# A change to a kernel

A Trainium2 kernel in raw Bass. Each change is traced through the code before it is run; then its result is given, and at the end why.

## The inputs

From the reference program:

~~~python
kernel_name = 'mk_flamingo_gated_d1_seqx_r8_8a0301'
~~~

The reference program's inputs, by name, type and shape:

~~~text
x: float32 [128, 64, 128]
ctx_1024: float32 [128, 64, 128]
g_xattn: float32 [1]
g_ffn: float32 [1]
L0_xattn_W_q: float32 [128, 128]
L0_xattn_b_q: float32 [128]
L0_xattn_W_k: float32 [128, 128]
L0_xattn_b_k: float32 [128]
L0_xattn_W_v: float32 [128, 128]
L0_xattn_b_v: float32 [128]
L0_xattn_W_o: float32 [128, 128]
L0_xattn_b_o: float32 [128]
L0_ffn_w_red: float32 [128, 16]
L0_ffn_wg: float32 [8, 16]
L0_ffn_W1: float32 [8, 128, 256]
L0_ffn_b1: float32 [8, 256]
L0_ffn_W2: float32 [8, 256, 128]
L0_ffn_b2: float32 [8, 128]
~~~

## The kernel

This version passes the check below. Parts that the changes do not touch are left out, as marked.

~~~python
from contextlib import ExitStack
import concourse.bass as bass
from concourse import mybir
ALU = mybir.AluOpType
ACT = mybir.ActivationFunctionType
F32 = mybir.dt.float32
BF16 = mybir.dt.bfloat16
U32 = mybir.dt.uint32
I32 = mybir.dt.int32
AX_X = mybir.AxisListType.X
P = 128
D = 128
H = 16
DK = D // H
S = 64
B = 128
N = B * S
CU = 4
CT = CU * P
NC = N // CT
NU = N // P
RT = 4
HI = H // RT
EPS = 1e-5
ISC = float(DK) ** -0.5
# ... lines 26 to 31 left out
NX = NE + 1
DX = D + NX
R_MEAN, R_RSTD, R_GATE, R_ID = DX - 1, DX, DX + 1, DX + 2
ROWS = N + P
NB = 16
LAG1, LAG2, LAGV, LAGO = 4, 10, 11, 12
# ... lines 38 to 42 left out
SLOTS = NU + LAGO
# ... lines 44 to 50 left out
def gated_block(nc, x, ctx_in, g_xattn, g_ffn, W_q, b_q, W_k, b_k, W_v, b_v, W_o, b_o, w_red, wg, W1, b1, W2, b2, out):
    es = ExitStack()
    with es:
        def sb(name, shape, dt=F32):
            return es.enter_context(nc.sbuf_tensor(name, shape, dt))
        def pb(name, shape, dt=F32):
            return es.enter_context(nc.psum_tensor(name, shape, dt))
        def sem(name):
            return es.enter_context(nc.semaphore(name))
        x_t = x.rearrange("(t two) s d -> (two s) t d", two=2)
        c_t = ctx_in.rearrange("(t two) s d -> (two s) t d", two=2)
        out_rows = out.rearrange("b s d -> (b s) d")
        records = nc.dram_tensor("records", [NE * ROWS + P, RW], F32, kind="Internal").ap()
        b2_parts = nc.dram_tensor("b2_parts", [3, NE * D], BF16, kind="Internal").ap()
        ident = sb("ident", [P, P])
        wq, wk = sb("wq", [P, D]), sb("wk", [P, D])
        wv = sb("wv", [P, 2, S])
        wqp, wkp = sb("wqp", [P, D]), sb("wkp", [P, D])
        brow, browp = sb("brow", [1, 2, D]), sb("browp", [1, 2, D])
        one, warm = sb("one", [1, 1]), sb("warm", [1, 1])
        b16 = sb("b16", [P, 2])
        bvc, bvb = sb("bvc", [P, 1]), sb("bvb", [P, D])
        bo, tgbo = sb("bo", [P, D]), sb("tgbo", [P, D])
        gx, tg, gf, tgf = (sb(n, [P, 1]) for n in ("gx", "tg", "gf", "tgf"))
# ... lines 75 to 81 stand in the diff
        par, bkp, upar = sb("par", [P, 2]), sb("bkp", [P, 2]), sb("upar", [P, CU, 2])
        mhalf = sb("mhalf", [P, CU])
        wred, wredT = sb("wred", [P, GD]), sb("wredT", [GD, P])
        wgs, wgn, wg2 = (sb(n, [NE, GD]) for n in ("wgs", "wgn", "wg2"))
        wgT = sb("wgT", [GD, NE])
        nrm = sb("nrm", [NE, 4])
        wmean = sb("wmean", [GD, 2])
        wc = sb("wc", [P, 32])
        w1 = sb("w1", [P, NE, HID])
        w2 = sb("w2", [P, NE, HH, D])
        w1l = sb("w1l", [P, NE, HID])
        bw = sb("bw", [P, 8])
        bhl = sb("bhl", [P, 3, 8], BF16)
        br = sb("br", [P, 2, 8])
        b2s = sb("b2s", [P, NE, D], BF16)
        pick = sb("pick", [P, P], BF16)
        tri, ones = sb("tri", [P, P], BF16), sb("ones", [P, P], BF16)
        XR = sb("XR", [P, NU, RW])
# ... lines 100 to 103 left out
        ve, rstd = sb("ve", [P, CU]), sb("rstd", [P, CU])
        std = [sb(f"std{i}", [P, CU]) for i in range(3)]
        gsq = [sb(f"gsq{i}", [P, CU]) for i in range(2)]
        gve, dev2, bmean = sb("gve", [P, CU]), sb("dev2", [P, D]), sb("bmean", [P, 2])
        xn = sb("xn", [P, CU, D])
        xT = [sb(f"xT{i}", [P, CT]) for i in range(2)]
        cT, xwT = sb("cT", [P, CT]), sb("xwT", [P, P])
        Qf = sb("Qf", [P, CT])
        qb = [sb(f"qb{i}", [P, CT], BF16) for i in range(2)]
        kb = sb("kb", [P, CT], BF16)
        kT = [sb(f"kT{i}", [P, CU, 2, 2, S]) for i in range(3)]
        Kd = [sb(f"Kd{i}", [P, HI, CT], BF16) for i in range(2)]
        Qd = [sb(f"Qd{i}", [P, 2, CT]) for i in range(3)]
        V = [sb(f"V{i}", [P, CU, H, 32]) for i in range(3)]
        mx = [sb(f"mx{i}", [P, RT, P // RT]) for i in range(2)]
# ... lines 119 to 125 stand in the diff
        oh = sb("oh", [P, NU, NE], BF16)
        pos = sb("pos", [P, NU], U32)
        gn = max(b - a for a, b in GROUPS)
        ex, ey, ky = (sb(n, [P, gn, NE]) for n in ("ex", "ey", "ky"))
        col = sb("col", [P, 6, gn])
        blank = sb("blank", [P, RW])
        eid, row = sb("eid", [P, NT], I32), sb("row", [P, NT], I32)
        tile_i, tile_no = sb("tile_i", [P, T1], I32), sb("tile_no", [P, T1])
        cmpt = sb("cmpt", [P, T1, NE])
        rowf, rsum = sb("rowf", [P, T1]), sb("rsum", [P, T1])
        tl = sb("tl", [P, 10, NE])
        ti = sb("ti", [P, 2, NE], I32)
        edge = sb("edge", [P, NE + 1])
        bpos = sb("bpos", [P, NE], I32)
        rr = [sb(f"rr{i}", [P, RW]) for i in range(NB)]
        fo = [sb(f"fo{i}", [P, D]) for i in range(NB)]
        fx = [sb(f"fx{i}", [P, D]) for i in range(2)]
        fxT = [sb(f"fxT{i}", [P, P]) for i in range(2)]
        w1s = [sb(f"w1s{i}", [P, HID]) for i in range(2)]
        fgT = [sb(f"fgT{i}", [P, HH, P]) for i in range(2)]
        sc = pb("sc", [P, RT, 512])
        pv = pb("pv", [P, 512])
        m0, m1, m2 = (pb(n, [P, 512]) for n in ("m0", "m1", "m2"))
        x_in = [sem(f"x_in{i}") for i in range(3)]
        c_in = [sem(f"c_in{i}") for i in range(2)]
        qk_in, w_in = sem("qk_in"), sem("w_in")
# ... lines 152 to 158 stand in the diff
        bhl_ok = sem("bhl_ok")
        chain = sem("chain")
        st_ok, mv_ok, ve_ok, rstd_ok, xn_ok, xb_ok = (
            sem(n) for n in ("st_ok", "mv_ok", "ve_ok", "rstd_ok", "xn_ok", "xb_ok"))
        xT_ps, cT_ps, xT_sb, cT_sb = (sem(n) for n in ("xT_ps", "cT_ps", "xT_sb", "cT_sb"))
        q_ps, k_ps, v_ps = (sem(n) for n in ("q_ps", "k_ps", "v_ps"))
        qb_ok, qf_ok, kb_ok, kT_ok, v_ok = (sem(n) for n in ("qb_ok", "qf_ok", "kb_ok", "kT_ok", "v_ok"))
        kd_in = [sem(f"kd_in{i}") for i in range(2)]
        qd_in = [sem(f"qd_in{i}") for i in range(3)]
# ... lines 168 to 174 stand in the diff
            sem(n) for n in ("wt_ps", "wt_ok", "woc_ps", "wox_ok", "std_ok", "peak_ok", "lead_ok"))
        diff_ok, ex_ok, oh_ok, cnt_ps, cnt_rd, pos_ok, gate_ok = (
            sem(n) for n in ("diff_ok", "ex_ok", "oh_ok", "cnt_ps", "cnt_rd", "pos_ok", "gate_ok"))
        rec_out, rec_late, fill_out, blank_out = (sem(n) for n in ("rec_out", "rec_late", "fill_out", "blank_out"))
        eid_ok, row_ok, bpos_ok = sem("eid_ok"), sem("row_ok"), sem("bpos_ok")
        r_in = [sem(f"r_in{i}") for i in range(NB)]
        scat = [sem(f"scat{i}") for i in range(NB)]
        f_xn, f_tr, f_xT, f_h, f_w, f_gT, f_o, f_out = (
            sem(n) for n in ("f_xn", "f_tr", "f_xT", "f_h", "f_w", "f_gT", "f_o", "f_out"))
        NQK, NWI, NWE = 4, 9, 1 + NE
        def pv_turn(k):
            return k - LAGV + 1
        def block_of(t, b):
            return slice(32 * t, 32 * t + 32), slice(S * b, S * b + S)
        def tokens(n, b):
            u = n % CU
            return slice(P * u + S * b, P * u + S * b + S)
        peak_at, lead_at, pick_at, count_at, place_at, gate_at = (
            {route_slots(g)[i]: g for g in range(LAST)} for i in range(6))
        gate_done_at = {k + (g < LAST - 1): g for k, g in gate_at.items()}
        sends = {8: (0, 4), 9: (3, 1), 10: (3, 1), 11: (3, 1), 12: (3, 1), 13: (3, 1), 14: (3, 1), 15: (8, 0), 16: (4, 4),
                 17: (4, 4), 18: (1, 7)}
        last_count = m0[:, 2 * P:2 * P + (GROUPS[LAST][1] - GROUPS[LAST][0] + 1) * NE]
        def first_of_four(i):
            return (i if i < T1 else i - T1) % 4 == 0
        def four(i):
            return range(i, min(i + 4, T1 if i < T1 else NT))
        block = es.enter_context(nc.Block())
        @block.sync
        def _(sp):
# ... lines 205 to 211 left out
            for p in range(2):
                sp.dma_start(wv[:, p, :].rearrange("k (h d) -> k h d", d=DK),
                             W_v.rearrange("k (h p d) -> p k h d", p=2, d=DK)[p]).then_inc(w_in, 16)
            sp.dma_start(wox[:, 0:D], W_o).then_inc(w_in, 16)
            sp.dma_start(gx[:, :], g_xattn.rearrange("(o n) -> o n", o=1).to_broadcast([P, 1])).then_inc(w_in, 16)
            sp.dma_start(gf[:, :], g_ffn.rearrange("(o n) -> o n", o=1).to_broadcast([P, 1])).then_inc(w_in, 16)
            sp.dma_start(bvc[:, :], b_v.rearrange("(n o) -> n o", o=1)).then_inc(w_in, 16)
            sp.dma_start(bo[:, :], b_o.rearrange("(o n) -> o n", o=1).to_broadcast([P, D])).then_inc(w_in, 16)
# ... lines 220 to 224 left out
            def weights(s):
                for e in range(2 * s - 2, 2 * s):
                    if 1 <= s < 5:
                        sp.dma_start(w1[:, e], W1[e]).then_inc(w1_in, 16)
                        sp.dma_start(w1l[:, e], W1[e, D - 1:D, :].to_broadcast([P, HID])).then_inc(w1_in, 16)
# ... lines 230 to 251 left out
            for s in range(NC):
# ... lines 253 to 259 left out
                for i in range(HI):
                    sp.dma_start(Kd[s % 2][i::HI, i, :], kb[i::HI, :]).then_inc(kd_in[s % 2], 16)
# ... lines 262 to 266 left out
                for i in range(HI):
                    sp.dma_start(Qd[s % 3][i::HI, i // 2, :], Qf[i::HI, :]).then_inc(qd_in[s % 3], 16)
# ... lines 269 to 272 left out
            def record(i):
# ... lines 274 to 276 left out
                if first_of_four(i):
                    row_of.update(zip(four(i), nc.values_load_multi_w_load_instructions(
                        row[0:1, four(i).start:four(i).stop], (mybir.EngineType.SP,), min_val=0, max_val=NE * ROWS,
                        skip_runtime_bounds_check_because="a count of rows, cut at the blank block's first")[1]))
# ... lines 281 to 293 left out
            sp.wait_ge(rec_late, 16 * (NU - EARLY))
# ... lines 295 to 300 left out
        def _(pool):
# ... lines 302 to 307 left out
            def deviation(c):
# ... lines 309 to 317 left out
                nc.gpsimd.tensor_tensor(std[c % 3][:, :], ve[:, :], rstd[:, :], ALU.mult).then_inc(std_ok, 1)
            def with_bias(c):
# ... lines 320 to 323 left out
                nc.gpsimd.tensor_tensor(X[:, CU * c:CU * c + CU, :], XC[c % 3][:, :, :],
                                        tgbo[:, :].rearrange("p (o d) -> p o d", o=1).to_broadcast([P, CU, D]),
                                        ALU.add).then_inc(xb_ok, 1)
            def norm(c):
                deviation(c)
                pool.wait_ge(xT_ps, c)
                for u in range(CU):
                    i = nc.gpsimd.tensor_scalar(xn[:, u, :], XC[c % 3][:, u, :], mv[c % 2][:, u, 0:1], rstd[:, u:u + 1],
                                                ALU.subtract, ALU.mult)
                i.then_inc(xn_ok, 1)
                with_bias(c)
            def gate_norm(c):
# ... lines 336 to 338 left out
                nc.gpsimd.tensor_scalar(gve[:, :], gsq[c % 2][:, :], 1.0 / D, EPS, ALU.mult, ALU.add).then_inc(gve_ok, 1)
# ... lines 340 to 345 left out
            def send(first, last):
                for u in range(first, last):
# ... lines 348 to 353 left out
            nc.gpsimd.memset(V[0][:, :, :, :], 0.0).then_inc(zero_p, 1)
            nc.gpsimd.memset(V[1][:, :, :, :], 0.0).then_inc(zero_p, 1)
# ... lines 356 to 359 left out
            nc.gpsimd.memset(V[2][:, :, :, :], 0.0).then_inc(zero_p, 1)
# ... lines 361 to 363 left out
            def constants():
# ... lines 365 to 374 left out
                nc.gpsimd.iota(pos[:, :].bitcast(I32), pattern=[[P, NU]], base=0, channel_multiplier=1).then_inc(pstep, 1)
# ... lines 376 to 384 left out
            def spread(c):
# ... lines 386 to 390 left out
                nc.gpsimd.tensor_tensor(MD[c % 2][:, :, :],
                                        mS[c % 2][:, :].rearrange("p (o t) -> p o t", o=1).to_broadcast([P, 2, P]),
                                        imask[:, :].rearrange("p (i o) -> p i o", o=1).to_broadcast([P, 2, P]),
                                        ALU.mult).then_inc(md_ok, 1)
# ... lines 395 to 420 left out
        def _(act):
# ... lines 422 to 428 left out
            def permuted(w, wp):
                nc.scalar.activation(wp[:, :].rearrange("p (t d i) -> p t d i", t=RT, d=DK),
                                     w[:, :].rearrange("p (t i d) -> p t d i", t=RT, d=DK), ACT.Copy).then_inc(perm_ok, 1)
            def permuted_biases():
                for i in range(2):
                    b_ = nc.scalar.activation(browp[:, i, :].rearrange("o (t d i) -> o t d i", t=RT, d=DK),
                                              brow[:, i, :].rearrange("o (t i d) -> o t d i", t=RT, d=DK), ACT.Copy)
                b_.then_inc(brow_ok, 1)
# ... lines 437 to 453 left out
            def squares(n):
                c, u = n // CU, n % CU
                act.wait_ge(x1_ok, n + 1)
# ... lines 457 to 473 left out
            def turned_weights():
                act.wait_ge(wt_ps, 1)
                nc.scalar.activation(wt[:, :, :].rearrange("p a c -> p (a c)"), pv[:, P:3 * P], ACT.Copy).then_inc(wt_ok, 1)
            def output_logits():
                act.wait_ge(woc_ps, 1)
                nc.scalar.activation(clog[:, :], pv[:, NX:2 * NX], ACT.Copy)
                nc.scalar.activation(wox[:, D:DX], pv[:, 0:NX], ACT.Copy).then_inc(wox_ok, 1)
# ... lines 481 to 485 left out
            def keys(s):
                act.wait_ge(k_ps, s + 1)
                if s >= 1:
                    act.wait_ge(kd_in[(s - 1) % 2], 16 * HI * ((s - 1) // 2 + 1))
# ... lines 490 to 496 left out
                i.then_inc(kT_ok, 1)
            def f_turned(k):
                act.wait_ge(f_tr, k + 1)
                if k >= 2:
                    act.wait_ge(f_h, k - 1)
                nc.scalar.activation(fxT[k % 2][:, :], sc[:, k % 2, 0:P], ACT.Copy).then_inc(f_xT, 1)
            def f_gelu(i):
                act.wait_ge(f_h, i + 1)
                if i >= 2:
                    act.wait_ge(f_o, i - 1)
                nc.scalar.activation(fgT[i % 2][:, :, :].rearrange("p m t -> p (m t)"), sc[:, 2 + i % 2, 0:HID],
                                     ACT.Gelu).then_inc(f_gT, 1)
            for k in range(SLOTS):
                s, j = k // CU, k % CU
                n = k - LAG2
                if 0 <= n < NU:
                    act.wait_ge(s2_ps, n + 1)
                    act.wait_ge(mxa_ok, min(k - LAG1 + 1, NU))
                    if n >= 2:
                        act.wait_ge(pv_ps, pv_turn(n - 2 + LAGV))
                    pt = PT[n % 2][:, :, :].rearrange("p (t i) q -> p t (i q)", t=RT)
                    nc.scalar.activation(pt[:, 0:2], sc[:, 0:2, 256:512], ACT.Exp)
                    act.wait_ge(mx_ok, min(k - LAG1 + 1, NU))
                    nc.scalar.activation(pt[:, 2:4], sc[:, 2:4, 256:512], ACT.Exp).then_inc(pt_ok, 1)
                if k == 7:
                    gate_weights_end()
                if k == 0:
                    turned_context(0)
                    permuted(wq, wqp)
                    permuted_biases()
                    bias_columns()
                    keys(0)
                if j == 0 and s < NC:
                    act.wait_ge(xT_ps, s + 1)
                    if s >= 2:
                        act.wait_ge(xw_ps, s - 1)
                    nc.scalar.activation(xT[s % 2][:, :], m0[:, :], ACT.Copy).then_inc(xT_sb, 1)
                if k == 0:
                    keys_turned(0)
                    act.wait_ge(w_in, 16 * NWI)
                    nc.scalar.activation(tg[:, :], gx[:, :], ACT.Tanh)
                    nc.scalar.activation(tgf[:, :], gf[:, :], ACT.Tanh).then_inc(tg_ok, 1)
                if j == 0 and 1 <= s < NC:
                    turned_context(s)
                if j == 1 and 1 <= s < NC:
                    keys(s)
                    keys_turned(s)
                if j == 2 and s < NC:
                    act.wait_ge(q_ps, s + 1)
                    if s >= 2:
                        act.wait_ge(s1_ps, CU * (s - 1))
                    nc.scalar.activation(qb[s % 2][:, :], m0[:, :], ACT.Identity, bias=b16[:, 0:1], scale=ISC).then_inc(qb_ok, 1)
                    if s >= 1:
                        act.wait_ge(qd_in[(s - 1) % 3], 16 * HI * ((s - 1) // 3 + 1))
                    nc.scalar.activation(Qf[:, :], m0[:, :], ACT.Identity, bias=b16[:, 0:1], scale=ISC).then_inc(qf_ok, 1)
                if j == 3 and s < NC:
                    act.wait_ge(v_ps, s + 1)
                    if s < 3:
                        act.wait_ge(zero_p, s + 1)
                    else:
                        act.wait_ge(pv_ps, pv_turn(CU * (s - 3) + CU - 1 + LAGV))
                    for p in range(2):
                        r = slice(S * p, S * p + S)
                        i = nc.scalar.activation(V[s % 3][r, :, :, DK * p:DK * p + DK].rearrange("p u h d -> p (u h) d"),
                                                 m1[r, :].rearrange("p (a d) -> p a d", d=DK), ACT.Copy)
                    i.then_inc(v_ok, 1)
                if j == 0 and 2 <= s < NC + 2:
                    act.wait_ge(mT_ps, s - 1)
                    if s >= 4:
                        act.wait_ge(md_ok, s - 3)
                    nc.scalar.activation(mS[s % 2][:, :], m2[:, 0:P], ACT.Copy, scale=-1.0).then_inc(mS_ok, 1)
                if j == 3 and 1 <= s < NC + 1:
                    act.wait_ge(xw_ps, s)
                    if s >= 2:
                        act.wait_ge(xwt_ps, s - 1)
                    nc.scalar.activation(xwT[:, :], m2[:, P:2 * P], ACT.Copy).then_inc(xwT_ok, 1)
                if k == 5:
                    reduced_weights()
                if k == 6:
                    turned_weights()
# ... lines 577 to 585 left out
                    f_turned(k - SLOTS + 2)
                if k == SLOTS - 1:
                    f_gelu(0)
            for k in range(2, NT + 1):
                if k < NT:
                    f_turned(k)
                if k == 2:
                    squares(NU - 1)
                f_gelu(k - 1)
                if k == 7:
                    gate_tanh(LAST)
        @block.vector
        def _(dve):
            vc = [0]
            def link(i):
# ... lines 601 to 609 stand in the diff
            nc.vector.memset(mx[0][:, :, :], 0.0)
            nc.vector.memset(mx[1][:, :, :], 0.0)
            nc.vector.memset(nrm[:, 3:4], 0.5)
            nc.vector.memset(wc[:, NX:32], 0.0)
            nc.vector.memset(wc[:, NE:NX], 1.0 / D)
            for i in range(2):
                nc.vector.memset(fx[i][:, D - 1:D], 1.0)
            nc.vector.memset(Qd[0][:, :, :], 0.0).then_inc(zero_v, 1)
            def stat(n):
                c, u = n // CU, n % CU
                if u == 0:
                    dve.wait_ge(x_in[c % 3], 16 * (c // 3 + 1))
                if c >= 1:
                    dve.wait_ge(mv_ok, n - CU + 1)
                nc.vector.bn_stats(st[:, u, :], XC[c % 3][:, u, :]).then_inc(st_ok, 1)
            def stat_sum(n):
                c, u = n // CU, n % CU
                dve.wait_ge(st_ok, n + 1)
                if c >= 2 and u == 0:
                    dve.wait_ge(xn_ok, c - 1)
                    dve.wait_ge(std_ok, c - 1)
                nc.vector.bn_aggr(mv[c % 2][:, u, :], st[:, u, :]).then_inc(mv_ok, 1)
                if u == CU - 1:
                    dve.wait_ge(mv_ok, n + 1)
                    if c >= 1:
                        dve.wait_ge(std_ok, c)
                    nc.vector.tensor_scalar_add(ve[:, :], mv[c % 2][:, :, 1], EPS).then_inc(ve_ok, 1)
            def norm(c):
# ... lines 638 to 640 left out
                for u in range(CU):
                    i = nc.vector.tensor_scalar(xn[:, u, :], XC[c % 3][:, u, :], mv[c % 2][:, u, 0:1], rstd[:, u:u + 1],
                                                ALU.subtract, ALU.mult)
                i.then_inc(xn_ok, 1)
            for n in range(CU):
                stat(n)
            for n in range(CU):
                stat_sum(n)
            nc.vector.memset(Kd[1][:, :, :].bitcast(U32), 0).then_inc(zero_v, 1)
            norm(0)
            for n in range(CU, 2 * CU):
                stat(n)
            for n in range(CU, 2 * CU):
                stat_sum(n)
            dve.wait_ge(w_in, 16 * NWI)
            nc.vector.tensor_copy(bvb[:, :], bvc[:, 0:1].to_broadcast([P, D])).then_inc(bvb_ok, 1)
            link(nc.vector.tensor_tensor(wg2[:, :], wgs[:, :], wgs[:, :], ALU.mult))
# ... lines 658 to 660 left out
            def bias_row():
                dve.wait_ge(bvo_ps, 1)
                link(nc.vector.tensor_tensor(tgbo[:, :], m2[:, 128:128 + D], bo[:, :], ALU.add))
                dve.wait_ge(tg_ok, 1)
                link(nc.vector.tensor_scalar(tgbo[:, :], tgbo[:, :], tg[:, 0:1], None, ALU.mult))
                link(nc.vector.tensor_reduce(bmean[:, 0:1], tgbo[:, :], AX_X, ALU.add))
                nc.vector.tensor_scalar_mul(bmean[:, 1:2], bmean[:, 0:1], 1.0 / D).then_inc(tgbo_ok, 1)
            def make_masks():
                with nc.allow_low_precision("zeros and ones"):
                    nc.vector.tensor_reduce(imask[:, :], ident[:, :].rearrange("p (a i l) -> p i a l", i=2, l=2),
                                            mybir.AxisListType.XY, ALU.add).then_inc(imask_ok, 1)
                link(nc.vector.tensor_reduce(usum[:, :].rearrange("p (a o) -> p a o", o=1),
                                             ident[:, :].rearrange("p (t a i) -> p a t i", t=RT, i=HI),
                                             mybir.AxisListType.XY, ALU.add))
                dve.wait_ge(par_ok, 1)
                link(nc.vector.tensor_tensor(upar[:, :, :], usum[:, 0:CU].rearrange("p (u o) -> p u o", o=1).to_broadcast([P, CU, 2]),
                                             par[:, :].rearrange("p (o l) -> p o l", o=1).to_broadcast([P, CU, 2]), ALU.mult))
# ... lines 678 to 683 stand in the diff
                link(nc.vector.reciprocal(nrm[:, 0:1], nrm[:, 2:3]))
                nc.vector.tensor_scalar(wgn[:, :], wgs[:, :], nrm[:, 0:1], None, ALU.mult).then_inc(wgn_ok, 1)
            def x_logits(c):
                dve.wait_ge(xwt_ps, c + 1)
                dve.wait_ge(mS_ok, c + 1)
                dve.wait_ge(std_ok, c + 1)
                nc.vector.tensor_tensor(XR[:, CU * c:CU * c + CU, D:D + NE],
                                        m2[:, 2 * P:3 * P].rearrange("p (u r) -> p u r", u=CU)[:, :, 0:NE],
                                        std[c % 3][:, :].rearrange("p (u o) -> p u o", o=1).to_broadcast([P, CU, NE]),
                                        ALU.mult).then_inc(lgx_ok, 1)
            def split_biases():
                dve.wait_ge(we_in, 16)
                link(nc.vector.tensor_copy(bhl[:, 0, :], bw[:, :]))
                link(nc.vector.tensor_tensor(br[:, 0, :], bw[:, :], bhl[:, 0, :], ALU.subtract))
                link(nc.vector.tensor_copy(bhl[:, 1, :], br[:, 0, :]))
                link(nc.vector.tensor_tensor(br[:, 1, :], br[:, 0, :], bhl[:, 1, :], ALU.subtract))
                nc.vector.tensor_copy(bhl[:, 2, :], br[:, 1, :]).then_inc(bhl_ok, 1)
            def wide(ap, m):
                return ap.rearrange("p (u o) -> p u o", o=1).to_broadcast([P, m, NE])
            def per_expert(ap, m):
                return ap.rearrange("p (o e) -> p o e", o=1).to_broadcast([P, m, NE])
            def route_peak(g):
# ... lines 706 to 708 left out
                dve.wait_ge(x1_ok, l)
                link(nc.vector.tensor_tensor(e_, XR[:, f:l, D:D + NE], per_expert(clog[:, 0:NE], m), ALU.add))
                nc.vector.tensor_reduce(c_[:, 0], e_, AX_X, ALU.max).then_inc(peak_ok, 1)
            def route_lead(g):
# ... lines 713 to 716 left out
                nc.vector.scalar_tensor_tensor(out=k_, in0=e_, scalar=0.0, in1=per_expert(rank[:, :], m), op0=ALU.is_equal,
                                               op1=ALU.mult).then_inc(lead_ok, 1)
# ... lines 719 to 732 left out
            def route_place(g):
# ... lines 734 to 737 left out
                link(nc.vector.tensor_tensor(k_, k_, oh[:, f:l, :], ALU.mult))
# ... lines 739 to 741 left out
                nc.vector.tensor_tensor(e_, e_, XR[:, f:l, R_RSTD:R_RSTD + 1].to_broadcast([P, m, NE]), ALU.mult).then_inc(diff_ok, 1)
            def route_gate(g):
# ... lines 744 to 747 left out
                if g == LAST:
                    e_, k_ = ey[:, 0:m, :], ky[:, 0:m, :]
                    link(nc.vector.tensor_scalar(k_, e_, -1.0, 1.0, ALU.mult, ALU.add))
                    link(nc.vector.reciprocal(k_, k_))
                    link(nc.vector.scalar_tensor_tensor(out=e_, in0=e_, scalar=1.0, in1=k_, op0=ALU.add, op1=ALU.mult))
                link(nc.vector.tensor_reduce(c_[:, 3], ey[:, 0:m, :], AX_X, ALU.add))
                link(nc.vector.reciprocal(c_[:, 4], c_[:, 3]))
                nc.vector.tensor_scalar(XR[:, f:l, R_GATE], c_[:, 4], tgf[:, 0:1], None, ALU.mult).then_inc(gate_ok, 1)
# ... lines 756 to 765 left out
            def tile_experts(first, count, ends):
                cm = cmpt[:, 0:count, :]
                link(nc.vector.tensor_tensor(cm, ends.rearrange("p (o e) -> p o e", o=1).to_broadcast([P, count, NE]),
                                             tile_no[:, 0:count].rearrange("p (t o) -> p t o", o=1).to_broadcast([P, count, NE]),
# ... lines 770 to 772 left out
            def tile_rows(first, count, jumps, shift):
                cm = cmpt[:, 0:count, :]
                link(nc.vector.tensor_tensor(cm, cm, jumps.rearrange("p (o e) -> p o e", o=1).to_broadcast([P, count, NE]),
                                             ALU.mult))
                link(nc.vector.tensor_scalar(rowf[:, 0:count], tile_no[:, 0:count], float(P), shift, ALU.mult, ALU.add))
# ... lines 778 to 781 left out
            def whole_tiles(part):
# ... lines 783 to 790 left out
                if part == 2:
                    nc.vector.memset(edge[:, 0:1], 0.0)
                    link(nc.vector.tensor_scalar_min(edge[:, 1:NE + 1], tl[:, 2, :], float(T1)))
                    link(nc.vector.tensor_scalar(tl[:, 4, :], tl[:, 0, :], float(-P), float(ROWS), ALU.mult, ALU.add))
# ... lines 795 to 799 left out
            def rest_tiles(part):
# ... lines 801 to 813 left out
                if part == 4:
                    nc.vector.memset(tl[:, 9, NE - 1:NE], float(NE * ROWS))
                    link(nc.vector.tensor_scalar(tl[:, 9, 0:NE - 1], tl[:, 9, 0:NE - 1], float(P), float(ROWS), ALU.mult, ALU.add))
                    link(nc.vector.tensor_scalar(tl[:, 4, 0:1], tl[:, 5, 0:1], float(P), None, ALU.mult))
# ... lines 818 to 821 left out
            def f_norm(i):
# ... lines 823 to 826 left out
                nc.vector.tensor_scalar(fx[p][:, 0:D - 1], rr[q][:, 0:D - 1], rr[q][:, R_MEAN:R_MEAN + 1], rr[q][:, R_RSTD:R_RSTD + 1],
                                        ALU.subtract, ALU.mult).then_inc(f_xn, 1)
            e_of = {}
            def f_weights(i):
                if first_of_four(i):
                    dve.wait_ge(eid_ok, 1 if i < T1 else 2)
                    e_of.update(zip(four(i), nc.values_load_multi_w_load_instructions(
                        eid[0:1, four(i).start:four(i).stop], (mybir.EngineType.DVE,), min_val=0, max_val=NE - 1,
                        skip_runtime_bounds_check_because="a count of experts, cut at the last one")[1]))
                if i == 0:
                    dve.wait_ge(bs_in, 32)
                if i >= 2:
                    dve.wait_ge(f_h, i - 1)
                nc.vector.tensor_copy(w1s[i % 2][:, :], w1[:, bass.ds(e_of.pop(i), 1), :].rearrange("p o h -> p (o h)")
                                      ).then_inc(f_w, 1)
            for k in range(SLOTS):
                s, j = k // CU, k % CU
                n = k - LAG1
                if 0 <= n < NU:
                    c, u = n // CU, n % CU
                    dve.wait_ge(s1_ps, n + 1)
                    if c >= 2 and u == 0:
                        dve.wait_ge(mT_ps, c - 1)
                    for t, done in ((0, mxa_ok), (2, mx_ok)):
                        nc.vector.tensor_reduce(mx[c % 2][:, t:t + 2, HI * u:HI * u + HI],
                                                sc[:, t:t + 2, 0:256].rearrange("p t (i k) -> p t i k", i=HI),
                                                AX_X, ALU.max).then_inc(done, 1)
# ... lines 854 to 860 stand in the diff
                    dve.wait_ge(xb_ok, n // CU + 1)
                    dve.wait_ge(lgx_ok, n // CU + 1)
                    nc.vector.scalar_tensor_tensor(out=XR[:, n, 0:DX], in0=pv[:, 2 * P:2 * P + DX], scalar=tg[:, 0:1], in1=XR[:, n, 0:DX],
# ... lines 864 to 877 stand in the diff
                if k == 2:
                    bias_row()
                if 5 <= k < 7:
                    i = nc.vector.memset(Qd[2][:, k - 5, :], 0.0)
                    if k == 6:
# ... lines 883 to 888 stand in the diff
                    route_peak(peak_at[k])
                if k in lead_at:
                    route_lead(lead_at[k])
                if k in pick_at:
                    route_pick(pick_at[k])
                if k in count_at:
                    route_count(count_at[k], m0)
                if k in place_at:
                    route_place(place_at[k])
                listed = route_slots(LISTED)[3]
                for part, at in enumerate((listed, listed + 1, listed + 5, listed + 6, listed + 7)):
                    if k == at:
                        whole_tiles(part)
                if k in (SLOTS - 4, SLOTS - 3):
                    f_weights(k - SLOTS + 4)
                if k >= SLOTS - 3:
                    f_norm(k - SLOTS + 3)
            def f_end(i):
# ... lines 907 to 910 left out
                nc.vector.scalar_tensor_tensor(out=fo[q][:, :], in0=(m0, m1)[i % 2][:, 0:D], scalar=rr[q][:, R_GATE:R_GATE + 1],
                                               in1=rr[q][:, 0:D], op0=ALU.mult, op1=ALU.add).then_inc(f_out, 1)
# ... lines 913 to 932 left out
        def _(pe):
            def setup_attention():
                pe.wait_ge(brow_ok, 1)
# ... lines 936 to 939 left out
            def setup_out():
                pe.wait_ge(bvb_ok, 1)
                pe.wait_ge(b16_ok, 1)
                nc.tensor.matmul(m2[:, 128:128 + D], bvb[:, :], wox[:, 0:D], start=True, stop=True).then_inc(bvo_ps, 1)
# ... lines 944 to 949 left out
            def setup_turn():
                nc.tensor.transpose(pv[:, P:2 * P], wox[:, 0:D], ident[:, :])
                nc.tensor.transpose(pv[:, 2 * P:3 * P], tgbo[:, :], ident[:, :]).then_inc(wt_ps, 1)
            def setup_logits():
                pe.wait_ge(wt_ok, 1)
                pe.wait_ge(wc_ok, 1)
                for a in range(2):
                    i = nc.tensor.matmul(pv[:, NX * a:NX * a + NX], wt[:, a, :], wc[:, 0:NX], start=True, stop=True,
                                         skip_group_check=True)
# ... lines 959 to 962 left out
            def scores2(n):
                c, u = n // CU, n % CU
                for t in range(RT):
                    r = slice(32 * t, 32 * t + 32)
                    nc.tensor.matmul(sc[:, t, 256:512].rearrange("p (b i q) -> p i b q", b=2, i=2),
                                     usel[r, u, :, :].rearrange("r l k -> r (l k)"),
                                     MD[c % 2][r, :, :].rearrange("r i (b q) -> r i b q", b=2),
                                     start=True, stop=False, skip_group_check=True)
                for b in range(2):
                    for t in range(RT):
                        r = slice(32 * t, 32 * t + 32)
                        m = nc.tensor.matmul(sc[:, t, 256 + P * b:256 + P * b + P].rearrange("p (i q) -> p i q", i=2),
                                             kT[c % 3][r, u, b, :, :].rearrange("r l k -> r (l k)"),
                                             Qd[c % 3][r, :, tokens(n, b)], start=False, stop=True, skip_group_check=True)
                m.then_inc(s2_ps, 1)
            def scores1(n):
                c = n // CU
                for t in range(RT):
                    for b in range(2):
                        r, o = block_of(t, b)
                        m = nc.tensor.matmul(sc[o, t, 0:256].rearrange("p (i k) -> p i k", i=HI),
                                             qb[c % 2][r, tokens(n, b)], Kd[c % 2][r, :, tokens(n, b)],
                                             start=True, stop=True, skip_group_check=True)
                m.then_inc(s1_ps, 1)
            def peaks(k):
                n = k - LAG1
                if 0 <= n < NU:
                    c = n // CU
                    if n % CU == 0:
                        pe.wait_ge(qb_ok, c + 1)
                        pe.wait_ge(kd_in[c % 2], 16 * HI * (c // 2 + 1))
# ... lines 994 to 996 left out
            def scores(k):
                n = k - LAG2
                if 0 <= n < NU:
                    c = n // CU
                    if n % CU == 0:
                        pe.wait_ge(md_ok, c + 1)
                        pe.wait_ge(kT_ok, c + 1)
                        pe.wait_ge(qd_in[c % 3], 16 * HI * (c // 3 + 1))
                    if n == 0:
                        pe.wait_ge(sel_ok, 1)
                        pe.wait_ge(wc_ok, 1)
                    else:
                        pe.wait_ge(pt_ok, n)
                    pe.wait_ge(mx_ok, min(k - LAG1, NU))
                    scores2(n)
            def count(g, o):
                f, l = GROUPS[g]
                m = l - f
                pe.wait_ge(oh_ok, g + 1)
                nc.tensor.matmul(o[:, 0:m * NE], tri[:, :], oh[:, f:l, :].rearrange("p u e -> p (u e)"), start=True, stop=False,
                                 skip_group_check=True)
                for u in range(m):
                    i = nc.tensor.matmul(o[:, (u + 1) * NE:(m + 1) * NE].rearrange("p (w e) -> p w e", e=NE), ones[:, :],
                                         oh[:, f + u:f + u + 1, :].to_broadcast([P, m - u, NE]), start=False, stop=(u == m - 1),
                                         skip_group_check=True)
                i.then_inc(cnt_ps, 1)
# ... lines 1023 to 1054 stand in the diff
                    last.then_inc(pv_ps, 1)
            def x_logits(c):
                pe.wait_ge(xT_sb, c + 1)
                pe.wait_ge(wc_ok, 1)
                if c >= 1:
                    pe.wait_ge(lgx_ok, c)
                for u in range(CU):
                    i = nc.tensor.matmul(m2[32 * u:32 * u + 32, P:2 * P], wc[:, :], xT[c % 2][:, P * u:P * u + P],
                                         start=True, stop=True, skip_group_check=True)
                i.then_inc(xw_ps, 1)
            def context(s):
                pe.wait_ge(c_in[s % 2], 16 * (s // 2 + 1))
                if s >= 1:
                    pe.wait_ge(v_ok, s)
                for u in range(CU):
                    i = nc.tensor.transpose(m1[:, P * u:P * u + P], C[s % 2][:, u, :], ident[:, :])
                i.then_inc(cT_ps, 1)
            def keys(s):
                pe.wait_ge(cT_sb, s + 1)
                if s == 0:
                    pe.wait_ge(perm_ok, 1)
# ... lines 1076 to 1079 left out
            def f_hidden(k):
# ... lines 1081 to 1083 left out
                for m in range(HH):
                    i = nc.tensor.matmul(sc[:, 2 + p, P * m:P * m + P],
                                         w1s[p][:, P * m:P * m + P],
                                         fxT[p][:, :], start=True, stop=True, skip_group_check=True)
                i.then_inc(f_h, 1)
            pe.wait_ge(ident_ok, 1)
            for k in range(SLOTS):
# ... lines 1091 to 1122 left out
                if j == 2 and s < NC:
                    pe.wait_ge(xT_sb, s + 1)
                    if s == 0:
                        pe.wait_ge(perm_ok, 2)
# ... lines 1127 to 1129 left out
                if j == 3 and s < NC:
                    pe.wait_ge(kb_ok, s + 1)
                    pe.wait_ge(kT_ok, s + 1)
                    for u in range(CU):
                        for b in range(2):
                            for p in range(2):
                                i = nc.tensor.matmul(m1[S * p:S * p + S, D * u + S * b:D * u + S * b + S],
                                                     cT[:, P * u + S * b:P * u + S * b + S], wv[:, p, :], start=True, stop=True,
                                                     skip_group_check=True)
# ... lines 1139 to 1157 left out
            def f_expert(k):
                e_of[k] = nc.values_load(eid[0:1, k:k + 1], (mybir.EngineType.PE,), min_val=0, max_val=NE - 1,
                                         skip_runtime_bounds_check_because="a count of experts, cut at the last one")
            def f_back(k):
# ... lines 1162 to 1167 left out
                nc.tensor.matmul(o, pick[:, :], b2s[:, bass.ds(e, 1), :].rearrange("p o c -> p (o c)"),
                                 start=True, stop=False, skip_group_check=True)
                for m in range(HH):
                    i = nc.tensor.matmul(o, fgT[p][:, m, :], w2[:, bass.ds(e, 1), m, :].rearrange("p o c -> p (o c)"),
                                         start=False, stop=(m == HH - 1), skip_group_check=True)
# ... lines 1173 to 1193 left out
def kernel(**inputs):
# ... lines 1195 to 1204 left out
    args.append(nc.dram_tensor("out_0", (B, S, D), F32, kind="ExternalOutput").ap())
# ... lines 1206 to 1208 left out
~~~

## The check

Each version is built for the chip and then run in the instruction-level simulator with its race detector on. The run must end, and the outputs must be finite and agree with the reference within bounds. A version can fail by a data race, a semaphore race, a deadlock, NaN or inf, wrong values, a read of memory that it has not written, or a refusal by the build. The simulator fills memory that was never written with NaN and refuses most reads of bytes that still belong to an earlier tile.

## Change 1, to the kernel above

~~~diff
--- before.py
+++ after.py
@@ -75,7 +75,7 @@
         wox = sb("wox", [P, DX])
         wt = sb("wt", [P, 2, P])
         clog = sb("clog", [P, NX])
-        kz = sb("kz", [P, 48])
+        hsel = sb("hsel", [P, 2])
         usum = sb("usum", [P, 8])
         usel = sb("usel", [P, CU, 2, S], BF16)
         imask = sb("imask", [P, 2], BF16)
@@ -119,7 +119,9 @@
         mS = [sb(f"mS{i}", [P, P], BF16) for i in range(2)]
         MD = [sb(f"MD{i}", [P, 2, P], BF16) for i in range(2)]
         PT = [sb(f"PT{i}", [P, H, S]) for i in range(2)]
-        rec = sb("rec", [P, P])
+        TV = sb("TV", [P, 2 * CU, 32])
+        rec = sb("rec", [P, 2 * CU, 2])
+        NV = sb("NV", [P, 2 * CU, 2, DK])
         OT = [sb(f"OT{i}", [P, P]) for i in range(2)]
         rank, ebase = sb("rank", [P, NE]), sb("ebase", [P, NE])
         base = [sb(f"base{i}", [P, NE]) for i in range(len(GROUPS))]
@@ -152,7 +154,7 @@
         we_in, bp_out, bs_in, w1_in, w1_ok = (sem(n) for n in ("we_in", "bp_out", "bs_in", "w1_in", "w1_ok"))
         ident_ok, const_ok, zero_v, zero_p = sem("ident_ok"), sem("const_ok"), sem("zero_v"), sem("zero_p")
         pstep, one_ok = sem("pstep"), sem("one_ok")
-        kz_ok, perm_ok, brow_ok, bvb_ok, sel_ok = (sem(n) for n in ("kz_ok", "perm_ok", "brow_ok", "bvb_ok", "sel_ok"))
+        hsel_ok, vden_ok, perm_ok, brow_ok, bvb_ok, sel_ok = (sem(n) for n in ("hsel_ok", "vden_ok", "perm_ok", "brow_ok", "bvb_ok", "sel_ok"))
         bcol_ps, b16_ok, tg_ok, bvo_ps, tgbo_ok = (sem(n) for n in ("bcol_ps", "b16_ok", "tg_ok", "bvo_ps", "tgbo_ok"))
         nrm_ok, wgn_ok, wgn_ps, wsum_ok, wgT_ok, wc_ps, wc_ok = (
             sem(n) for n in ("nrm_ok", "wgn_ok", "wgn_ps", "wsum_ok", "wgT_ok", "wc_ps", "wc_ok"))
@@ -168,7 +170,8 @@
         md_ok = sem("md_ok")
         imask_ok, par_ok, bkp_ok = sem("imask_ok"), sem("par_ok"), sem("bkp_ok")
         s1_ps, mxa_ok, mx_ok, mT_ps, mS_ok, s2_ps, pt_ok = (sem(n) for n in ("s1_ps", "mxa_ok", "mx_ok", "mT_ps", "mS_ok", "s2_ps", "pt_ok"))
-        pv_ps, rec_ok, ot_ok, x1_ok = (sem(n) for n in ("pv_ps", "rec_ok", "ot_ok", "x1_ok"))
+        pv_ps, tv_ok, rec_ok, nv_ok, ot_ok, x1_ok = (
+            sem(n) for n in ("pv_ps", "tv_ok", "rec_ok", "nv_ok", "ot_ok", "x1_ok"))
         gsq_ok, gve_ok, g_pay, xw_ps, xwT_ok, xwt_ps, lgx_ok = (
             sem(n) for n in ("gsq_ok", "gve_ok", "g_pay", "xw_ps", "xwT_ok", "xwt_ps", "lgx_ok"))
         wt_ps, wt_ok, woc_ps, wox_ok, std_ok, peak_ok, lead_ok = (
@@ -601,9 +604,9 @@
                 vc[0] += 1
                 i.then_inc(chain, 1)
                 dve.wait_ge(chain, vc[0])
-            link(nc.vector.memset(kz[:, :], 0.0))
-            nc.vector.memset(kz[0:S, 16:16 + DK], 1.0)
-            nc.vector.memset(kz[S:P, 16 + DK:32], 1.0).then_inc(kz_ok, 1)
+            link(nc.vector.memset(hsel[:, :], 0.0))
+            nc.vector.memset(hsel[0:S, 0:1], 1.0)
+            nc.vector.memset(hsel[S:P, 1:2], 1.0).then_inc(hsel_ok, 1)
             nc.vector.memset(Kd[0][:, :, :].bitcast(U32), 0).then_inc(zero_v, 1)
             dve.wait_ge(ident_ok, 1)
             nc.vector.tensor_reduce(par[:, :], ident[:, :].rearrange("p (a l) -> p l a", l=2), AX_X, ALU.add).then_inc(par_ok, 1)
@@ -678,6 +681,12 @@
                 nc.vector.tensor_copy(usel[:, :, :, :].rearrange("p u l k -> p (u l) k"),
                                       upar[:, :, :].rearrange("p u (l o) -> p (u l) o", o=1).to_broadcast([P, 2 * CU, S])
                                       ).then_inc(sel_ok, 1)
+            def v_sums(i):
+                dve.wait_ge(hsel_ok, 1)
+                dve.wait_ge(zero_p, i + 1)
+                nc.vector.tensor_copy(V[i][:, :, :, 2 * DK:2 * DK + 2].rearrange("p u h r -> p (u h) r"),
+                                      hsel[:, :].rearrange("p (o l) -> p o l", o=1).to_broadcast([P, CU * H, 2])
+                                      ).then_inc(vden_ok, 1)
             def gate_weights():
                 dve.wait_ge(nrm_ok, 2)
                 link(nc.vector.tensor_scalar_max(nrm[:, 2:3], nrm[:, 1:2], 1e-4))
@@ -854,7 +863,7 @@
                 n = k - LAGV
                 if 0 <= n < NU:
                     dve.wait_ge(pv_ps, pv_turn(k))
-                    nc.vector.reciprocal(rec[:, :], pv[:, P:2 * P]).then_inc(rec_ok, 1)
+                    nc.vector.transpose(TV[:, :, :].rearrange("p a r -> p (a r)"), pv[:, 0:2 * P]).then_inc(tv_ok, 1)
                 n = k - LAGO
                 if 0 <= n < NU:
                     dve.wait_ge(pv_ps, pv_turn(k))
@@ -864,14 +873,22 @@
                                                    op0=ALU.mult, op1=ALU.add).then_inc(x1_ok, 1)
                 n = k - LAGV
                 if 0 <= n < NU:
+                    dve.wait_ge(tv_ok, n + 1)
+                    nc.vector.reciprocal(rec[:, :, :], TV[:, :, 2 * DK:2 * DK + 2]).then_inc(rec_ok, 1)
+                if 2 * CU <= k + 6 < NU:
+                    stat_sum(k + 6)
+                if 0 <= n < NU:
                     dve.wait_ge(rec_ok, n + 1)
-                    nc.vector.tensor_tensor(OT[n % 2][:, :], pv[:, 0:P], rec[:, :], ALU.mult).then_inc(ot_ok, 1)
+                    nc.vector.tensor_tensor(NV[:, :, :, :], TV[:, :, 0:2 * DK].rearrange("p a (l d) -> p a l d", l=2),
+                                            rec[:, :, :].rearrange("p a (l o) -> p a l o", o=1).to_broadcast([P, 2 * CU, 2, DK]),
+                                            ALU.mult).then_inc(nv_ok, 1)
+                if 2 * CU <= k + 7 < NU:
+                    stat(k + 7)
+                if 0 <= n < NU:
+                    dve.wait_ge(nv_ok, n + 1)
+                    nc.vector.transpose(OT[n % 2][:, :], NV[:, :, :, :].rearrange("p a l d -> p (a l d)")).then_inc(ot_ok, 1)
                 if j == 1 and 2 <= s < NC + 2:
                     x_logits(s - 2)
-                if 2 * CU <= k + 6 < NU:
-                    stat_sum(k + 6)
-                if 2 * CU <= k + 7 < NU:
-                    stat(k + 7)
                 if k == 1:
                     gate_weights()
                     make_masks()
@@ -883,6 +900,8 @@
                         i.then_inc(zero_v, 1)
                 if k == 10:
                     split_biases()
+                if k in (3, 4, 7):
+                    v_sums((3, 4, 7).index(k))
                 if k in gate_done_at:
                     route_gate(gate_done_at[k])
                 if k in peak_at:
@@ -1023,32 +1042,29 @@
             def values(k):
                 n, no = k - LAGV, k - LAGO
                 if k == LAGV:
-                    pe.wait_ge(kz_ok, 1)
+                    pe.wait_ge(vden_ok, 3)
                     pe.wait_ge(wox_ok, 1)
                 if no >= 1:
                     pe.wait_ge(x1_ok, min(no, NU))
-                if no >= 0:
-                    pe.wait_ge(ot_ok, min(no + 1, NU))
                 last = None
                 if 0 <= n < NU:
                     c, u = n // CU, n % CU
                     pe.wait_ge(pt_ok, n + 1)
                     if u == 0:
                         pe.wait_ge(v_ok, c + 1)
+                    if n >= 1:
+                        pe.wait_ge(tv_ok, n)
                     vf = V[c % 3][:, :, :, :].rearrange("p u h r -> p (u h r)")
-                    for i in range(2):
-                        for t in range(RT):
-                            nc.tensor.matmul(pv[32 * t:32 * t + 32, P:2 * P].rearrange("p (b q) -> p b q", b=2),
-                                             kz[:, 16 - 16 * i:48 - 16 * i], PT[n % 2][:, HI * t + i:HI * t + HI:2, :],
-                                             start=(i == 0), stop=False, skip_group_check=True)
                     for i in range(2):
                         for b in range(2):
                             for t in range(RT):
-                                at = 32 * (H * u + 8 * b + 2 * t + i) - 16 * i
-                                last = nc.tensor.matmul(pv[32 * t:32 * t + 32, S * b:S * b + S], vf[:, at:at + 32],
-                                                        PT[n % 2][:, HI * t + 2 * b + i, :], start=False, stop=(i == 1),
-                                                        skip_group_check=True)
+                                at = 32 * (H * u + 8 * b + 2 * t + i)
+                                last = nc.tensor.matmul(
+                                    pv[32 * t:32 * t + 32, P * b:P * b + P].rearrange("p (h i q) -> p i h q", h=2, i=2)[:, i],
+                                    vf[:, at:at + 32], PT[n % 2][:, HI * t + 2 * b + i, :].rearrange("p (h q) -> p h q", h=2),
+                                    start=True, stop=True, skip_group_check=True)
                 if 0 <= no < NU:
+                    pe.wait_ge(ot_ok, no + 1)
                     last = nc.tensor.matmul(pv[:, 2 * P:2 * P + DX], OT[no % 2][:, :], wox[:, :], start=True, stop=True,
                                             skip_group_check=True)
                 if last is not None:
~~~

### Trace

1. The hunks, in order.
- `kz` [P,48] becomes `hsel` [P,2].
- `rec` shrinks to [P,8,2]; `TV` [P,8,32] and `NV` [P,8,2,8] are new.
- `kz_ok` gives way to `hsel_ok` and `vden_ok`; `tv_ok` and `nv_ok` are added.
- DVE start: memsets of `hsel`.
- `v_sums(i)` writes columns 16:18 of `V[i]`.
- DVE slot: the reciprocal of PSUM becomes a 32x32 block transpose, a reciprocal, a multiply and a second transpose into `OT`. `stat_sum` and `stat` move between these and ahead of `x_logits`.
- `v_sums` runs at k = 3, 4, 7.
- PE `values`: the denominator matmuls go, the value matmuls become single with `start=True`, the `ot_ok` wait moves down, and `tv_ok` is waited for.

2. `hsel`. The first memset is linked; the two ones-memsets touch disjoint bytes, and the second carries `hsel_ok`. VectorE is strict FIFO by the Trainium skill's TensorE page, but its VectorE page warns that a same-engine read-after-write needs a semaphore. `v_sums` has `dve.wait_ge(hsel_ok, 1)`, after the last memset in the queue. Result: rows 0..63 hold (1,0), rows 64..127 hold (0,1).

3. `v_sums`. Who else writes `V[i]`? Pool zeroes the whole tensor and increments `zero_p`; ACT writes columns 0:8 on rows 0..63 and 8:16 on rows 64..127. `dve.wait_ge(zero_p, i + 1)` orders the Pool memset first, and columns 16:18 meet no ACT byte. PE waits `vden_ok` 3 at k = 11, and `v_ok` for each chunk. ACT later rewrites only columns 0:16, so the sums last through all 16 chunks. At k = 7 DVE needs `zero_p` 3. The third memset stands in Pool's opening before `constants`; lines 356 to 359 between are left out, so what they wait for cannot be checked.

4. Value matmuls, layout. PT partition is (l,k), with l the head parity, and its head index is 4t+2b+i. `at = 32*(16u+8b+2t+i)` picks V's 32 columns: 0..7 are parity 0, 8..15 parity 1, 16 and 17 the two sums, the rest zero. For t=1, b=1, i=0, u=0: at = 320, V head 10 = 8+2. The output is `pv[32:64, 128:256]` viewed (h i q), so q = 32h+q' falls in column 128b+64h+32i+q'. Shapes: output [32,2,32], moving [128,2,32], stationary [128,32]. The 16 matmuls cover rows 0..127 and columns 0..255 once each.

5. Does `start=True` on each spoil another group in the bank? The Trainium skill's PSUM page says `first_mm` clears bits, not data, over bank and quadrants. Each output gets one matmul only and nothing accumulates, so cleared bits cost nothing. The `OT` matmul at columns 256 on also starts fresh.

6. Transposes. The input is [128,256] fp32 in PSUM, and VectorE may read PSUM at any dtype. The blocks are 32x32 and independent, both dimensions multiples of 32. With a = 4b+2h+i, `TV[32t+q', a, r]` = pv[32t+r, 32a+q']. `rec` takes r = 16, 17, sums of exponentials. `NV[., a, l, d]` has flat column 16a+8l+d = 64b+32h+16i+8l+d. The second block transpose gives `OT[32t+16i+8l+d, 64b+32h+q']`: the row is 8*(4t+2i+l)+d, head-major, and the column is token 64b+q. This is what `wox` contracts with. The removed code offset its V window by -16i, giving the same row, so the layout is unchanged.

7. Operands of the multiply: free shape [8,2,8] on all three; TV steps (32,8,1), rec (2,1,0), NV (16,8,1). That is three free dimensions, the 3-D patterns named for `tensor_tensor`. All start at partition 0, so no quadrant hazard arises.

8. Same-engine chains on DVE. `tv_ok` n+1 is waited before the reciprocal, `rec_ok` n+1 before the multiply, `nv_ok` n+1 before the transpose. Overwrites: TV and rec at slot k+1 follow the `nv_ok` wait of slot k. NV at slot k+1 is written while the OT transpose of slot k might still read it? PE `values(k+1)` waits `ot_ok` no+1 = n+1 before its last matmul, which bumps `pv_ps`, and DVE waits `pv_ps` `pv_turn(k+1)`. Closed by that path. OT[n%2] is reused two slots later, after `pv_ps` covers its matmul.

9. PSUM bank `pv`. Does PE write numerators while DVE still reads the bank? At k = 11: n = 0, no `tv_ok` wait; `wox_ok` is waited, after ACT's setup reads of `pv` for the logits. At k = 12: `tv_ok` 1, and no x1 read exists yet. At k = 40: n = 29, no = 28, waits `x1_ok` 28 and `tv_ok` 29. DVE slot 39 made tv for n = 28 and x1 for n = 27, the 28th, so both readers are done. The rest of slot 39's chain reads only SBUF. At k = 75 (SLOTS = 76): n = 64, only the output matmul runs; `x1_ok` 63 and `ot_ok` 64 cover both readers. So the moved `ot_ok` wait is replaced by `tv_ok` for this hazard, and still guards the OT read.

10. `pv_ps` count. `last.then_inc` fires once per slot, 1 at k = 11 up to 65 at k = 75; `pv_turn(75)` = 65. ACT's PT reuse waits are unaltered.

11. Moved statistics: can they form a cycle with `ot_ok`? `stat_sum(k+6)` still follows `stat(k+6)` of slot k-1. For u = 3, k = 4c-3: `std_ok` c needs `deviation(c-1)`, which reuses the std buffer read by `x_logits(c-4)`; that ran one chunk earlier, since slot 4c-3 runs `x_logits(c-3)`. For u = 0, `xn_ok` c-1 needs `norm(c-2)`, hence `xT_ps` c-2, PE work many slots back. x1 of the slot still precedes the statistics, and `bias_row` and `gate_weights` already came after them. PE needs this slot's `ot_ok` only in `values(k+1)`. Pool's loop order is left out; the printed lags leave room.

12. Space and names: growth is about 0.9 KB per partition, with the total not formable; three more semaphores. No printed line still uses `kz`.

13. Weighing: no fault is established. The riskiest new access is PE overwriting `pv[:, 0:256]` before slot k-1's chain ends; `pe.wait_ge(tv_ok, n)` with the `x1_ok` wait closes it. What remains is the transpose's builder rules and the unseen Pool order. The forecast is a pass.

Verdict before the run: it passes the check (chance of passing: 83 in 100).

### Result

The version passed the check. It also gave the right result on a Trainium2 chip.

## Why change 1 passed

A near version failed with a data race:

~~~text
PsumBankConflict: PSUM bank conflict (core 0): DVE READ(pv) and the earlier PE WRITE(pv) both use PSUM bank 4, partitions 0-31, and nothing orders them: the earlier instruction is PE instruction #239 and engine DVE is only synchronized with PE instructions through #238.
Prior Instruction I-6632 :  PE Matmult wait:S[ot_ok]>=1 out=[dt.float32@pv_set+256:[[512, 128], [1, 137]]] in=[dt.float32@wox_set:[[137, 128], [1, 137]], dt.float32@OT0_set:[[128, 128], [1, 128]]] start_tensor_calc=True stop_tensor_calc=True tile_size=(128, 128) tile_position=(0, 0)  update:S[po_ps]++1
[cut]
~~~

From that version to this one (the hunks that bear on the fault; 3 others are left out):

~~~diff
--- before.py
+++ after.py
@@ -186,4 +186,6 @@
             sem(n) for n in ("f_xn", "f_tr", "f_xT", "f_h", "f_w", "f_gT", "f_o", "f_out"))
         NQK, NWI, NWE = 4, 9, 1 + NE
+        def pv_turn(k):
+            return k - LAGV + 1
         def block_of(t, b):
             return slice(32 * t, 32 * t + 32), slice(S * b, S * b + S)
@@ -861,9 +863,9 @@
                 n = k - LAGV
                 if 0 <= n < NU:
-                    dve.wait_ge(pv_ps, n + 1)
+                    dve.wait_ge(pv_ps, pv_turn(k))
                     nc.vector.transpose(TV[:, :, :].rearrange("p a r -> p (a r)"), pv[:, 0:2 * P]).then_inc(tv_ok, 1)
                 n = k - LAGO
                 if 0 <= n < NU:
-                    dve.wait_ge(po_ps, n + 1)
+                    dve.wait_ge(pv_ps, pv_turn(k))
                     dve.wait_ge(xb_ok, n // CU + 1)
                     dve.wait_ge(lgx_ok, n // CU + 1)
@@ -1043,4 +1045,7 @@
                     pe.wait_ge(vden_ok, 3)
                     pe.wait_ge(wox_ok, 1)
+                if no >= 1:
+                    pe.wait_ge(x1_ok, min(no, NU))
+                last = None
                 if 0 <= n < NU:
                     c, u = n // CU, n % CU
@@ -1055,15 +1060,14 @@
                             for t in range(RT):
                                 at = 32 * (H * u + 8 * b + 2 * t + i)
-                                m = nc.tensor.matmul(
+                                last = nc.tensor.matmul(
                                     pv[32 * t:32 * t + 32, P * b:P * b + P].rearrange("p (h i q) -> p i h q", h=2, i=2)[:, i],
                                     vf[:, at:at + 32], PT[n % 2][:, HI * t + 2 * b + i, :].rearrange("p (h q) -> p h q", h=2),
                                     start=True, stop=True, skip_group_check=True)
-                    m.then_inc(pv_ps, 1)
                 if 0 <= no < NU:
                     pe.wait_ge(ot_ok, no + 1)
-                    if no >= 1:
-                        pe.wait_ge(x1_ok, no)
-                    nc.tensor.matmul(pv[:, 2 * P:2 * P + DX], OT[no % 2][:, :], wox[:, :], start=True, stop=True,
-                                     skip_group_check=True).then_inc(po_ps, 1)
+                    last = nc.tensor.matmul(pv[:, 2 * P:2 * P + DX], OT[no % 2][:, :], wox[:, :], start=True, stop=True,
+                                            skip_group_check=True)
+                if last is not None:
+                    last.then_inc(pv_ps, 1)
             def x_logits(c):
                 pe.wait_ge(xT_sb, c + 1)
~~~

The easiest place to break is the shared bank of `pv`. In a slot where n and no are both valid, PE writes `pv[:, 0:256]` and then the output product at `pv[:, 2 * P:2 * P + DX]`, while DVE block-transposes columns 0:256.

The PSUM page gives the rule: different engines must be kept apart by bank and quadrant, and disjoint columns do not help. The message applies it to bank 4, partitions 0-31.

The near version put `m.then_inc(pv_ps, 1)` on the last value matmul and let DVE go on `pv_ps`, n + 1. The output matmul came after that increment and raised only `po_ps`. The message names that matmul (`wait:S[ot_ok]>=1`, `S[po_ps]++1`), with DVE synchronized only through #238. The DVE instruction is cut off; it is likely the transpose for n = 1 at k = 12.

Here both branches assign `last`, and `last.then_inc(pv_ps, 1)` fires once per slot. `dve.wait_ge(pv_ps, pv_turn(k))` therefore covers the output matmul too, since matmuls complete in program order (PSUM page).

The reverse direction is held by `pe.wait_ge(x1_ok, min(no, NU))` ahead of the value matmuls and by `pe.wait_ge(tv_ok, n)`. The near version waited for `x1_ok` only after the value matmuls; what that alone would do is not run.

The trace in hindsight. The forecast was right. Steps 9 and 10 decided it, but only in part. Step 9 tests PE overwriting the bank while DVE reads, and its values recount correctly: tv_ok 29 and x1_ok 28 at k = 40, x1_ok 63 and ot_ok 64 at k = 75.

The near version's hazard is the other direction, DVE reading while the same slot's output matmul still writes. It is never posed; step 10 records the line that closes it, "once per slot", only as a count.

The pass settles the doubts about the two transposes and the Pool order behind steps 3 and 11, where left-out lines were needed. The separate chip run gave the right result.

To carry over. When one engine writes several regions of a PSUM bank and another reads part of it, check that the reader's wait covers the last write to that bank in the slot, or that each later write in the slot waits for the reader, and that the next slot's first write waits for every reader.
